# A change to a kernel

A Trainium2 kernel in Tile. Each change is traced through the code before it is run; then its result is given, and at the end why.

## The reference

~~~python
import numpy as np
import jax
import jax.numpy as jnp
def _softmax(x, axis=-1):
    return jax.nn.softmax(x, axis=axis)
def _gelu(x):
    return jax.nn.gelu(x, approximate=True)
def _silu(x):
    return jax.nn.silu(x)
def _sigmoid(x):
    return jax.nn.sigmoid(x)
def _layernorm(x, axis=-1, eps=1e-05):
    m = jnp.mean(x, axis=axis, keepdims=True)
    v = jnp.var(x, axis=axis, keepdims=True)
    return (x - m) / jnp.sqrt(v + eps)
def _scatter_add(tgt, idx, src, axis=0):
    return tgt.at[idx].add(src)
def _segment_sum(src, seg, n):
    return jax.ops.segment_sum(src, seg, n)
kernel_name = 'mk_cond_resid_d1_seqx_r2_0a40cd'
def setup_inputs(seed: int=0):
    np.random.seed(seed)
    _w = jnp.asarray
    def _rec_inputs():
        import jax
        import jax.numpy as jnp
        _rk = jax.random.key(seed)
        x = -0.000125 + 0.9999 * jax.random.normal(jax.random.fold_in(_rk, 1), (8, 512, 512), jnp.float32)
        _lenS = 512 - jax.random.randint(jax.random.fold_in(_rk, 7), (8,), 0, max(1, 512 // 4) + 1, jnp.int32)
        _lenS2 = 512 - jax.random.randint(jax.random.fold_in(_rk, 8), (8,), 0, max(1, 512 // 4) + 1, jnp.int32)
        cond_1024 = -0.00493535 + 1.00056 * jax.random.normal(jax.random.fold_in(_rk, 11), (8, 512), jnp.float32)
        return (x, cond_1024)
    x, cond_1024 = _rec_inputs()
    def _L0_cond_setup():
        import jax, jax.numpy as jnp
        import numpy as np
        INPUT_DIM = 512
        LATENT_DIM = 512
        key = jax.random.key(seed)
        ks = jax.random.split(key, 8)
        B, T = (64, 256)
        concat_dim = INPUT_DIM + LATENT_DIM
        s = lambda fan_in: 1.0 / np.sqrt(fan_in)
        return {'x': jax.random.normal(ks[0], (B, T, INPUT_DIM), dtype=jnp.float32), 'h0': jax.random.normal(ks[1], (B, LATENT_DIM), dtype=jnp.float32), 'w_W': jax.random.uniform(ks[2], (concat_dim, 2 * LATENT_DIM), jnp.float32, -s(concat_dim), s(concat_dim)), 'w_b': jax.random.uniform(ks[3], (2 * LATENT_DIM,), jnp.float32, -s(concat_dim), s(concat_dim)), 'wx_W': jax.random.uniform(ks[4], (INPUT_DIM, LATENT_DIM), jnp.float32, -s(INPUT_DIM), s(INPUT_DIM)), 'wx_b': jax.random.uniform(ks[5], (LATENT_DIM,), jnp.float32, -s(INPUT_DIM), s(INPUT_DIM)), 'wh_W': jax.random.uniform(ks[6], (LATENT_DIM, LATENT_DIM), jnp.float32, -s(LATENT_DIM), s(LATENT_DIM)), 'wh_b': jax.random.uniform(ks[7], (LATENT_DIM,), jnp.float32, -s(LATENT_DIM), s(LATENT_DIM))}
    _L0_cond_all = _L0_cond_setup()
    _L0_cond_in = {k: v for k, v in _L0_cond_all.items() if k in ('w_W', 'w_b', 'wx_W', 'wx_b', 'wh_W', 'wh_b')}
    del _L0_cond_all
    return {'x': x, 'cond_1024': cond_1024, 'L0_cond_w_W': _L0_cond_in['w_W'], 'L0_cond_w_b': _L0_cond_in['w_b'], 'L0_cond_wx_W': _L0_cond_in['wx_W'], 'L0_cond_wx_b': _L0_cond_in['wx_b'], 'L0_cond_wh_W': _L0_cond_in['wh_W'], 'L0_cond_wh_b': _L0_cond_in['wh_b']}
def reference(x, cond_1024, L0_cond_w_W, L0_cond_w_b, L0_cond_wx_W, L0_cond_wx_b, L0_cond_wh_W, L0_cond_wh_b):
    import jax
    import jax.numpy as jnp
    def _L0_cond_ref(x, h0, w_W, w_b, wx_W, wx_b, wh_W, wh_b):
        import jax, jax.numpy as jnp
        import numpy as np
        INPUT_DIM = 512
        LATENT_DIM = 512
        xT = jnp.swapaxes(x, 0, 1)
        def step(h, x_t):
            fused = jax.nn.sigmoid(jnp.concatenate([x_t, h], axis=-1) @ w_W + w_b)
            hidden_state, output_state = jnp.split(fused, 2, axis=-1)
            memory_state = x_t @ wx_W + wx_b + hidden_state * (h @ wh_W + wh_b)
            h_new = output_state * h + (1.0 - output_state) * jnp.tanh(memory_state)
            return (h_new, h_new)
        _, hs = jax.lax.scan(step, h0, xT)
        return jnp.swapaxes(hs, 0, 1)
    x = x + _L0_cond_ref(x, cond_1024, L0_cond_w_W, L0_cond_w_b, L0_cond_wx_W, L0_cond_wx_b, L0_cond_wh_W, L0_cond_wh_b)
    return x
_drawn_inputs = setup_inputs
def setup_inputs(seed=0):
    import zlib
    import numpy as np
    out = dict(_drawn_inputs(seed))
    spreads = {}
    factors = {'L0_cond_w_b': 25.789, 'L0_cond_wx_b': 2.765, 'L0_cond_wh_b': 5.617}
    for name, (base, spread) in spreads.items():
        noise = np.random.default_rng([zlib.crc32(name.encode()), seed]).standard_normal(out[name].shape)
        drawn = base * np.exp(spread * noise) if base else spread * noise
        out[name] = jnp.asarray(drawn.astype(out[name].dtype))
    for name, factor in factors.items():
        out[name] = (out[name] * factor).astype(out[name].dtype)
    return out
~~~

## The kernel

This version passes the check below.

~~~python
from contextlib import ExitStack
import concourse.bass as bass
import concourse.tile as tile
from concourse import mybir
from concourse._compat import with_exitstack
F32 = mybir.dt.float32
BF16 = mybir.dt.bfloat16
AF = mybir.ActivationFunctionType
ALU = mybir.AluOpType
PSUM = bass.MemoryType.PSUM
P = 128
NQ = 4
GS = 4
HS = 12
B = 8
HU = 64
DVE_FILL = 23
IDLE = 3
SYNC = mybir.DependencyInfo(mybir.DependencyClass.Sync, mybir.DependencyReason.DATA)
ORDER = "A0 B0 A1 A2 A3 B1 B2 B3 C0 C1 C2 C3"
FIRST = "A0 A1 A2 A3 x x x x B0 B1 B2 B3 C0 C1 C2 C3"
BANKS = {"A": 192, "B": 128, "C": 64}
W = 384
LO, HI = slice(0, 64), slice(64, 128)
XC = slice(64, 448)
AL, BE, GA, DE = (0, LO), (0, HI), (1, LO), (1, HI)
SLOTS = [
    [("P7", 1), ("E", 1)],
    [("P1", 0), ("P2", 0)],
    [("P1", 1), ("P2", 1)],
    [("P4", 0), ("P3", 0)],
    [("P4", 1), ("P3", 1)],
    [("P5", 0), ("P6", 0)],
    [("P7", 0), ("P6", 1)],
]
SHARE = [384, 384, 384, 384, 288, 288, 288, 288]
XP = {"A": slice(0, 192), "X": slice(192, 320), "C": slice(320, 384), "B": slice(384, 512)}
@with_exitstack
def tile_cond_rnn_residual(
    ctx: ExitStack,
    tc: tile.TileContext,
    x: bass.AP,
    xh: bass.AP,
    xr: bass.AP,
    wx_d: bass.AP,
    wa_d: bass.AP,
    wb_d: bass.AP,
    wb3_d: bass.AP,
    bias_d: bass.AP,
    out: bass.AP,
    TC: int,
):
    nc = tc.nc
    NCH = x.shape[0]
    T = NCH * TC
    NG = T // GS
    LAST = NG // 2 - 1
    const = ctx.enter_context(tc.tile_pool(name="const", bufs=1))
    xin_p = ctx.enter_context(tc.tile_pool(name="xin", bufs=4))
    out_p = ctx.enter_context(tc.tile_pool(name="outp", bufs=3))
    work = ctx.enter_context(tc.tile_pool(name="work", bufs=4))
    psum = ctx.enter_context(tc.tile_pool(name="psum", bufs=1, space=PSUM))
    xins = {}
    NX = NQ * HS * B
    head = const.tile([P, NX + NQ * B], F32, name="head")
    nc.scalar.dma_start(out=head, in_=xh)
    hin = head[:, NX:].rearrange("p (k b) -> p k b", k=NQ)
    def load_part(c, n):
        if c < NCH:
            if c not in xins:
                xins[c] = xin_p.tile([P, 2, NQ, TC * B // 2], F32, tag="xin", name=f"xin_{c}")
            e, k = divmod(n, 2)
            w = TC * B
            nc.sync.dma_start(
                out=xins[c][:, e, 2 * k : 2 * k + 2],
                in_=x[c][:, w * n : w * n + w].rearrange("p (k n) -> p k n", k=2),
            )
    def load_x(c, half=slice(0, 2)):
        if c < NCH:
            if c not in xins:
                xins[c] = xin_p.tile([P, 2, NQ, TC * B // 2], F32, tag="xin", name=f"xin_{c}")
            return nc.sync.dma_start(
                out=xins[c][:, half], in_=x[c].rearrange("p (e k n) -> p e k n", e=2, k=NQ)[:, half]
            ).ins
    def x_of(c, k, t, n):
        if c == 0:
            first, t0 = (head[:, :NX], 0) if t < HS else (rest, HS)
            return first.rearrange("p (k n) -> p k n", k=NQ)[:, k, (t - t0) * B : (t - t0 + n) * B]
        e, t = divmod(t, TC // 2)
        return xins[c][:, e, k, t * B : (t + n) * B]
    rest = const.tile([P, NQ * (TC - HS) * B], F32, name="rest")
    rows4 = const.tile([P, 512], F32, name="rows4")
    nc.vector.memset(rows4, 0.0)
    nc.scalar.dma_start(out=rows4[0:128:32], in_=bias_d)
    wx = const.tile([P, NQ, NQ, 384], F32, name="wx")
    for k in range(NQ):
        nc.sync.dma_start(out=wx[:, k], in_=wx_d[k])
    wa = const.tile([P, NQ, NQ, 192], F32, name="wa")
    for k in range(NQ):
        nc.sync.dma_start(out=wa[:, k], in_=wa_d[k])
    nc.sync.dma_start(out=rest, in_=xr)
    wb = const.tile([P, NQ, NQ, 192], F32, name="wb")
    nc.sync.dma_start(out=wb[:, :3], in_=wb_d)
    nc.sync.dma_start(out=wb[:, 3], in_=wb3_d)
    def wh(bank, k, j):
        return wa[:, k, j] if bank == "A" else wb[:, k, j, {"C": slice(0, 64), "B": slice(64, 192)}[bank]]
    def pair(n, name, rows, slots):
        return const.tile([P, 2, rows, slots], F32, name=name).rearrange("p c n s -> p n c s")
    NH = 2 * GS
    hT = [[pair(n, f"hT{n}{i}", 32, 3) for i in range(NH)] for n in "AB"]
    md0 = [[pair(n, f"md0{n}{i}", 32, 2) for i in range(2)] for n in "AB"]
    md1 = [[pair(n, f"md1{n}{i}", 32, 2) for i in range(2)] for n in "AB"]
    hd0 = [[pair(n, f"hd0{n}{i}", B, 3) for i in range(2)] for n in "AB"]
    zeros = const.tile([P, 512], F32, name="zeros")
    nc.vector.memset(zeros, 0.0)
    none = const.tile([P, 128], BF16, name="none")
    nc.vector.memset(none, 0.0)
    ones = const.tile([P, NQ, 32], F32, name="ones")
    nc.vector.memset(ones, 0.0)
    for j in range(NQ):
        nc.vector.memset(ones[32 * j : 32 * j + 1, j], 1.0)
    nc.scalar.activation(const.tile([P, 1], F32, name="table"), zeros[:, :1], AF.Sigmoid)
    for n, t_ in enumerate(hd0[0] + hd0[1] + md0[0] + md0[1] + hT[0] + hT[1]):
        (nc.vector if n < DVE_FILL else nc.gpsimd).memset(t_, 0.0)
    for t_ in hd0[0] + hd0[1]:
        nc.gpsimd.memset(t_[:, :, :, 1], -1.0)
    idle = const.tile([P, IDLE], F32, name="idle")
    tw = [const.tile([P, 2, 2, W], F32, name=f"tw{n}") for n in range(4)]
    sx = [[const.tile([P, 2, GS * B], F32, name=f"sx{n}{q}") for q in range(2)] for n in range(4)]
    step_bias = const.tile([P, W], F32, name="stepbias")
    both = const.tile([P, W], F32, name="both")
    more = const.tile([P, W], F32, name="more")
    even = const.tile([P, 512], F32, name="even")
    odd = const.tile([P, 512], F32, name="odd")
    def state(hf, i, slot=2):
        s = i % GS
        return hT[hf][i % NH][:, B * s : B * s + B, :, slot]
    ctx.enter_context(tc.manual_schedule())
    cs = psum.tile([P, 512], F32, name="cs")
    wide = [{n: psum.tile([P, 512], F32, name=f"{n}{q}") for n in "AB"} for q in range(2)]
    banks = [
        {"A": wide[q]["A"][:, : BANKS["A"]],
         "B": wide[q]["B"][:, : BANKS["B"]],
         "C": cs[:, HU * q : HU * q + HU]}
        for q in range(2)
    ]
    xps = [psum.tile([P, 512], F32, name=f"xp{q}") for q in range(2)]
    piece = psum.tile([P, 512], F32, name="eps")
    eps = piece[HI, :W]
    def mm(out_, lhsT, rhs, start=False):
        nc.tensor.matmul(
            out_, lhsT, rhs, start=start, stop=False, skip_group_check=True
        )
    for t_ in [cs, banks[0]["A"], banks[0]["B"], banks[1]["A"]]:
        mm(t_, none, none[:, :1].broadcast_to([P, t_.shape[1]]), start=True)
    def warm():
        mm(xps[1], zeros[:, :128], zeros)
    mm(xps[1], zeros[:, :128], zeros, start=True)
    warm()
    bias = const.tile([P, 512], F32, name="bias")
    for hf in range(2):
        for slot in (0, 2):
            nc.vector.tensor_copy(
                state(hf, 0, slot), hin[:, 2 * hf : 2 * hf + 2].rearrange("p c b -> p b c")
            )
    written = {}
    def act(key, out_, in_, func, **kw):
        inst = nc.scalar.activation(out_, in_, func, **kw).ins
        if key in written:
            tc.declare_no_dep(inst, written[key], reason="ordered through VectorE")
        written[key] = inst
        return inst
    def prefill(g):
        c, t0 = divmod(g * GS, TC)
        to = piece if g == 2 else xps[g % 2]
        for k in range(NQ):
            for j in range(NQ):
                mm(to[32 * j : 32 * j + 32, XC], x_of(c, k, t0, GS), wx[:, k, j, :], start=k == 0)
            yield
    def keep(g):
        nc.vector.tensor_tensor(
            source(g)[:, XC], (piece if g == 2 else xps[g % 2])[:, XC], bias[:, XC], ALU.add
        )
    def source(g):
        return xps[g % 2] if g // 2 == LAST else (even, odd)[g % 2]
    def spread(g, names):
        for n in names:
            nc.scalar.copy(banks[g % 2][n], source(g)[:, XP[n]])
    def turn_x(g, hf):
        c0 = XP["X"].start + HU * hf
        nc.vector.transpose(
            md1[hf][g % 2][:, :, :, 1].rearrange("p n c -> p c n"), source(g)[:, c0 : c0 + HU]
        )
    def reg(r, c=XC):
        return xps[r[0]][r[1], c]
    def wx_of(kh, ch):
        return wx[:, 2 * kh : 2 * kh + 2, 2 * ch : 2 * ch + 2]
    def x_half(o, n, kh):
        return x_of(o // 2, slice(2 * kh, 2 * kh + 2), 8 * (o % 2) + GS * n, GS)
    def weight_sum(n, k=slice(0, 2), j=slice(0, 2)):
        a, b = [
            (wx_of(0, 1), wx_of(0, 0)),
            (wx_of(1, 1), tw[0]),
            (wx_of(1, 1), wx_of(0, 1)),
            (wx_of(1, 0), tw[1]),
        ][n]
        nc.vector.tensor_tensor(tw[n][:, k, j], a[:, k, j], b[:, k, j], ALU.subtract)
    def x_sum(o, n):
        t_ = [q[o % 2] for q in sx]
        a, b, op = [
            (x_half(o, 1, 0), x_half(o, 1, 1), ALU.add),
            (t_[0], x_half(o, 0, 0), ALU.subtract),
            (x_half(o, 0, 0), x_half(o, 1, 0), ALU.subtract),
            (x_half(o, 0, 1), t_[1], ALU.subtract),
        ][n]
        nc.gpsimd.tensor_tensor(t_[n], a, b, op)
    def product(o, name, k, c0, c1):
        if not 2 <= o < LAST:
            return
        t_ = [q[o % 2] for q in sx]
        to, lhs, rhs = {
            "P1": (AL, lambda: x_half(o, 0, 0), wx_of(0, 0)),
            "P2": (DE, lambda: t_[0], tw[0]),
            "P3": (BE, lambda: t_[1], tw[1]),
            "P4": (AL, lambda: x_half(o, 0, 1), wx_of(1, 0)),
            "P5": (GA, lambda: t_[2], tw[2]),
            "P6": (BE, lambda: t_[3], wx_of(1, 1)),
            "P7": (GA, lambda: x_half(o, 1, 1), tw[3]),
            "E": (None, lambda: t_[2], tw[2]),
        }[name]
        for j in range(2):
            r = slice(32 * j, 32 * j + 32)
            out_ = eps[r, c0:c1] if to is None else reg(to, slice(XC.start + c0, XC.start + c1))[r]
            mm(out_, lhs()[:, k], rhs[:, k, j, c0:c1], start=to is None and c0 == 0)
    def last_products(g):
        c, t0 = divmod(g * GS, TC)
        for n in range(6):
            at = 256 * n
            while at < 256 * n + 256:
                k, c0 = divmod(at, W)
                c1 = min(W, c0 + 256 * n + 256 - at)
                for j in range(NQ):
                    mm(
                        xps[g % 2][32 * j : 32 * j + 32, XC.start + c0 : XC.start + c1],
                        x_of(c, k, t0, GS),
                        wx[:, k, j, c0:c1],
                    )
                at += c1 - c0
            yield
    def x_step(o, u):
        at = sum((SHARE * 2)[5 : u if u > 4 else u + 8]) - SHARE[5] // 3
        o += 2 if u > 4 else 1
        end = at + SHARE[u]
        while at < end:
            n, c0 = divmod(at, W)
            c1 = min(W, c0 + end - at)
            for pair_, (name, k) in enumerate(SLOTS[n % 7]):
                product(o + n // 7 - (n % 7 == 0 and pair_ == 0), name, k, c0, c1)
            at += c1 - c0
    def take(it, n=None):
        while n is None or n > 0:
            if next(it, it) is it:
                return
            n = None if n is None else n - 1
    first = [prefill(g) for g in range(4)]
    for k in range(NQ):
        for g in range(3):
            take(first[g], 1)
        if k == 0:
            mm(wide[1]["B"], ones.rearrange("p j m -> p (j m)"), rows4, start=True)
            nc.vector.tensor_copy(bias, wide[1]["B"])
            for t_ in (even, odd):
                nc.gpsimd.tensor_copy(t_, bias)
    keep(0)
    spread(0, "ABC")
    for hf in range(2):
        turn_x(0, hf)
    keep(1)
    keep(2)
    weight_sum(2)
    last = [last_products(2 * LAST + n) for n in range(2)]
    pool_done = {}
    for i in range(T):
        g, s = divmod(i, GS)
        c, t = divmod(i, TC)
        ps = banks[g % 2]
        if s == 1 and c > 0:
            load_part(c + 3, t // GS)
        if t == 0:
            ot = out_p.tile([P, TC, NQ, B], F32, tag="ot", name=f"ot_{c}")
        for n in (ORDER if i else FIRST).split():
            if n == "x":
                take(first[3], 1)
                continue
            bank, k = n[0], int(n[1])
            hs = hT[k // 2][i % NH][:, :, k % 2, 2]
            for j in range(NQ):
                mm(ps[bank][32 * j : 32 * j + 32, :], hs, wh(bank, k, j))
        if T - 17 <= i < T - 5:
            take(last[i >= T - 11], 1)
        elif i > 4:
            x_step(*divmod(i, 2 * GS))
        rows = slice(B * s, B * s + B)
        def scan(c_, out_, d0, d1):
            return nc.vector.tensor_tensor_scan(
                *[t_[:, :, c_].rearrange("p n c s -> p (n c s)") for t_ in (out_, d0, d1)],
                0.0,
                ALU.mult,
                ALU.add,
            ).ins
        pa = ps["A"]
        raw = {
            "h": (pa[:, :HU], ps["B"][:, HU:]),
            "z": (pa[:, HU : 2 * HU], ps["C"]),
            "r": (pa[:, 2 * HU :], ps["B"][:, :HU]),
        }
        def turned(n, hf):
            t_ = work.tile([P, 2, 32], F32, tag=f"t{n}{hf}", name=f"t{n}{hf}_{i}")
            inst = nc.vector.transpose(t_.rearrange("p c n -> p (c n)"), raw[n][hf]).ins
            return t_[:, :, rows], inst
        r_done = [None, None]
        h_done = [None, None]
        def turn_r(hf):
            tr, _ = turned("r", hf)
            r_done[hf] = act(
                ("r", hf, g % 2, s),
                md0[hf][g % 2][:, rows, :, 1].rearrange("p n c -> p c n"),
                tr,
                AF.Sigmoid,
            )
        def turn_h(hf):
            inst = nc.vector.transpose(
                md1[hf][g % 2][:, :, :, 0].rearrange("p n c -> p c n"), raw["h"][hf]
            ).ins
            h_done[hf] = inst
            if hf == 0 and i + 1 - NH in pool_done:
                tc.add_manual_dep(inst, pool_done[i + 1 - NH].name, SYNC)
        def turn_z(hf):
            tz, _ = turned("z", hf)
            if hf == 0:
                inst = nc.vector.memset(idle[:, IDLE - 1 :], 0.0).ins
                tc.add_manual_dep(inst, h_done[0].name, SYNC)
            act(
                ("zc", hf, i % 2),
                hd0[hf][i % 2][:, :, :, 2].rearrange("p n c -> p c n"),
                tz,
                AF.Sigmoid,
                scale=-1.0,
            )
        ms = [
            work.tile([P, 2, B, 2], F32, tag=f"m{hf}", name=f"m{hf}_{i}").rearrange("p c n s -> p n c s")
            for hf in range(2)
        ]
        def memory(hf, q):
            c_ = slice(q, q + 1)
            scan(c_, ms[hf], md0[hf][g % 2][:, rows], md1[hf][g % 2][:, rows])
            act(("n", hf, q, i % NH), state(hf, i, 1)[:, :, c_], ms[hf][:, :, c_, 1], AF.Tanh)
        def update(hf, q):
            s1 = (i + 1) % GS
            new = hT[hf][(i + 1) % NH][:, B * s1 : B * s1 + B]
            return scan(slice(q, q + 1), new, hd0[hf][i % 2], hT[hf][i % NH][:, rows])
        turn_r(0)
        turn_h(0)
        turn_z(0)
        memory(0, 0)
        memory(0, 1)
        if i == 0:
            weight_sum(0)
        turn_r(1)
        turn_h(1)
        update(0, 0)
        turn_z(1)
        tc.add_manual_dep(update(0, 1), r_done[1].name, SYNC)
        if i == T - 1:
            nc.gpsimd.tensor_tensor(
                ot[:, t, :2, :].rearrange("p c n -> p n c"),
                x_of(c, slice(0, 2), t, 1).rearrange("p c n -> p n c"),
                state(0, T),
                ALU.add,
            )
        memory(1, 0)
        memory(1, 1)
        update(1, 0)
        update(1, 1)
        for hf in range(2):
            act(("h", hf, (i + 1) % NH), state(hf, i + 1, 0), state(hf, i + 1), AF.Copy)
        if i < 3:
            inst = load_x(i + 1)
            if i == 0:
                tc.add_manual_dep(inst, r_done[1].name, SYNC)
        o, u = divmod(i, 2 * GS)
        nxt, two = o < LAST, o + 2 < LAST
        sums = 0 < o < LAST - 1
        if i in (T - 18, T - 16):
            nc.scalar.copy(xps[0 if i == T - 18 else 1], bias)
        if o == LAST:
            if u == 2:
                spread(2 * o + 1, "AB")
                turn_x(2 * o + 1, 0)
                turn_x(2 * o + 1, 1)
            elif u == 3:
                spread(2 * o + 1, "C")
        elif u == 0:
            if o == 0:
                spread(1, "A")
            if sums:
                nc.scalar.copy(reg(BE), reg(AL))
                nc.scalar.copy(both[LO], reg(DE))
                x_sum(o + 1, 3)
            turn_x(2 * o + 1, 0)
            turn_x(2 * o + 1, 1)
        elif u == 1:
            if sums:
                nc.scalar.copy(more[HI], eps)
            spread(2 * o + 1, "BC" if o == 0 else "AC")
        elif u == 2:
            if sums:
                nc.vector.tensor_tensor(reg(GA), reg(BE), more[HI], ALU.add)
                nc.scalar.copy(even[LO, XC], reg(AL))
            if o:
                spread(2 * o + 1, "B")
        elif u == 3:
            if sums:
                nc.vector.tensor_tensor(odd[HI, XC], reg(GA), both[LO], ALU.add)
                nc.scalar.copy(both[HI], reg(DE))
            if two:
                x_sum(o + 2, 2)
        elif u == 4:
            if o == 0:
                keep(3)
            if two:
                nc.scalar.copy(reg(AL), bias[LO, XC])
                x_sum(o + 2, 0)
        elif u == 5:
            if sums:
                nc.vector.tensor_tensor(even[HI, XC], reg(BE), both[HI], ALU.add)
            if two:
                nc.scalar.copy(reg(DE), step_bias[HI])
        elif u == 6 and nxt:
            spread(2 * o + 2, "AB")
            turn_x(2 * o + 2, 0)
        elif u == 7 and nxt:
            if o:
                nc.scalar.copy(odd[LO, XC], reg(GA))
            spread(2 * o + 2, "C")
            turn_x(2 * o + 2, 1)
            if two:
                x_sum(o + 2, 1)
        if 1 <= i < 9:
            weight_sum(1 if i < 5 else 3, *divmod((i - 1) % 4, 2))
        if i == 2:
            nc.scalar.copy(step_bias[HI], bias[LO, XC])
            nc.gpsimd.tensor_tensor(step_bias[HI], bias[HI, XC], step_bias[HI], ALU.subtract)
        for n in range(IDLE - 1):
            nc.vector.memset(idle[:, n : n + 1], 0.0)
        def add(hf, engine):
            return engine.tensor_tensor(
                ot[:, t, 2 * hf : 2 * hf + 2, :].rearrange("p c n -> p n c"),
                x_of(c, slice(2 * hf, 2 * hf + 2), t, 1).rearrange("p c n -> p n c"),
                state(hf, i + 1),
                ALU.add,
            ).ins
        def store(t0):
            n = NQ * B
            nc.sync.dma_start(
                out=out[c][:, n * t0 : n * (t + 1)],
                in_=ot[:, t0 : t + 1].rearrange("p t k b -> p (t k b)"),
            )
        if i == T - 1:
            add(1, nc.vector)
            store(TC - GS)
            continue
        for hf in (1, 0):
            pool_done[i + 1] = add(hf, nc.gpsimd)
        if s == GS - 1:
            store(t - GS + 1)
            if t == TC - 1:
                xins.pop(c, None)
_OUTS = [((8, 512, 512), "float32")]
def kernel(**inputs):
    import numpy as _np
    import concourse.bacc as _bacc
    import concourse.tile as _tile
    from concourse import mybir as _mybir
    from concourse.bass_utils import run_bass_kernel_spmd as _run
    f = {k: _np.ascontiguousarray(v) for k, v in inputs.items()}
    x = f["x"]
    Bn, T, D = x.shape
    TC = 16
    NCH = T // TC
    c_ = _np.ascontiguousarray
    def units(a):
        a = a.reshape((4, 4, 32) + a.shape[1:])
        a = _np.moveaxis(a, 1, 2)
        return a.reshape((128, 4) + a.shape[3:])
    w, wxm, whm = f["L0_cond_w_W"], f["L0_cond_wx_W"], f["L0_cond_wh_W"]
    wb_, wxb, whb = f["L0_cond_w_b"], f["L0_cond_wx_b"], f["L0_cond_wh_b"]
    def quads(a):
        return a.reshape(-1, 4, 128)
    def cat(*parts):
        return _np.concatenate([quads(a)[:, :, u] for a, u in parts], 2)
    half_a, half_b, both = slice(0, 64), slice(64, 128), slice(0, 128)
    r, z = w[:, :512], w[:, 512:]
    def chunks(a):
        return c_(units(a).swapaxes(0, 1))
    wx_d = chunks(cat((z[:D], half_a), (r[:D], half_a), (wxm, both), (z[:D], half_b), (r[:D], half_b)))
    wa_d = chunks(cat((whm, half_a), (z[D:], half_a), (r[D:], half_a)))
    wb = units(cat((z[D:], half_b), (r[D:], half_b), (whm, half_b)))
    wb_d, wb3_d = c_(wb[:, :3]), c_(wb[:, 3])
    rb, zb = wb_[:512], wb_[512:]
    bias_d = c_(
        cat((whb, half_a), (zb, half_a), (rb, half_a), (wxb, both), (zb, half_b), (rb, half_b), (whb, half_b))[0]
    )
    xd = units(_np.moveaxis(x, 2, 0))
    first, more = (xd[..., n].swapaxes(2, 3).reshape(128, -1) for n in (slice(0, HS), slice(HS, TC)))
    xd = xd.reshape(128, 4, Bn, NCH, 2, TC // 2).transpose(3, 0, 4, 1, 5, 2)
    xd = c_(xd).reshape(NCH, 128, 4 * TC * Bn)
    h0 = units(f["cond_1024"].T).reshape(128, 4 * Bn)
    xh_d = c_(_np.concatenate([first, h0], 1))
    nc = _bacc.Bacc("TRN2", target_bir_lowering=False, num_devices=1)
    arrays, args = {}, []
    for name, a in (
        ("x", xd), ("xh", xh_d), ("xr", c_(more)), ("wx", wx_d), ("wa", wa_d), ("wb", wb_d), ("wb3", wb3_d), ("bias", bias_d),
    ):
        arrays[f"in_{name}_dram"] = a
        args.append(
            nc.dram_tensor(f"in_{name}_dram", a.shape, _mybir.dt.from_np(a.dtype), kind="ExternalInput").ap()
        )
    args.append(nc.dram_tensor("out_0_dram", xd.shape, _mybir.dt.float32, kind="ExternalOutput").ap())
    with _tile.TileContext(nc) as tc:
        tile_cond_rnn_residual(tc, *args, TC)
    o = _run(nc, [arrays], core_ids=[0]).results[0]["out_0_dram"]
    o = o.reshape(NCH, 4, 32, TC, 4, Bn).transpose(5, 0, 3, 1, 4, 2)
    return c_(o).reshape(Bn, T, D)
~~~

## The check

Each version is built for the chip and then run in the instruction-level simulator with its race detector on. The run must end, and the outputs must be finite and agree with the reference within bounds. A version can fail by a data race, a semaphore race, a deadlock, NaN or inf, wrong values, a read of memory that it has not written, or a refusal by the build. The simulator fills memory that was never written with NaN and refuses most reads of bytes that still belong to an earlier tile. Tile gives a tile its slot at its first write; tiles of one tag take their slots in the order in which the code first writes them, while other ready work may be reordered; a deadlock over slots is found when the kernel is built.

## Change 1, to the kernel above

~~~diff
--- before.py
+++ after.py
@@ -21,19 +21,38 @@
 FIRST = "A0 A1 A2 A3 x x x x B0 B1 B2 B3 C0 C1 C2 C3"
 BANKS = {"A": 192, "B": 128, "C": 64}
 W = 384
-LO, HI = slice(0, 64), slice(64, 128)
 XC = slice(64, 448)
-AL, BE, GA, DE = (0, LO), (0, HI), (1, LO), (1, HI)
-SLOTS = [
-    [("P7", 1), ("E", 1)],
-    [("P1", 0), ("P2", 0)],
-    [("P1", 1), ("P2", 1)],
-    [("P4", 0), ("P3", 0)],
-    [("P4", 1), ("P3", 1)],
-    [("P5", 0), ("P6", 0)],
-    [("P7", 0), ("P6", 1)],
-]
-SHARE = [384, 384, 384, 384, 288, 288, 288, 288]
+NB = 96
+SPAN = 32
+FIRST_BLOCK, LAST_BLOCK = 2, 29
+LEAD = 19
+CELLS = [(0, q) for q in (1, 2, 3, 4, 5, 6, 7)] + [(1, q) for q in (4, 1, 2, 3, 5, 6, 7)]
+BIASED = (0, 4)
+WINDOWS = """
+0:1 0:1' 0:2 | 0:3 0:3' 0:2' | 0:5 0:5' 0:4 | 0:7 0:7' 0:4' | 0:6 0:6' 1:1 |
+1:1' 1:2 1:2' | 1:3 1:3' 1:4 | 1:5 1:5' 1:4' | 1:7 1:7' 1:6 | 1:6' 2:1 2:1' |
+2:3 2:3' 2:2 | 2:5 2:5' 2:2' | 2:7 2:7' 2:4 | 2:6 2:6' 2:4' |
+3:1 3:1' 3:2 | 3:3 3:3' 3:2' | 3:5 3:5' 3:4 | 3:7 3:7' 3:4' | 3:6 3:6' 4:1 |
+4:1' 4:2 4:2' | 4:3 4:3' 4:4 | 4:5 4:5' 4:4' | 4:7 4:7' 4:6 | 4:6' 5:1 5:1' |
+5:3 5:3' 5:2 | 5:5 5:5' 5:2' | 5:7 5:7' 5:4 | 5:6 5:6' 5:4' |
+6:1 6:1' 6:2 6:2' | 6:3 6:3' 6:4 6:4' | 6:5 6:5' 6:6 | 6:7 6:7' 6:6'
+""".split("|")
+BETWEEN = {
+    0: "ab0", 1: "bc0 e0", 2: "y22.0", 3: "y11.0 y21.0", 4: "y12.0",
+    5: "ab1", 6: "bc1 e1", 7: "y22.1 y11.1", 8: "y21.1", 9: "y12.1 ab2",
+    10: "bc2 V0", 11: "e2 y22.2", 12: "y21.2 U0", 13: "y12.2 y11.2",
+    14: "ab3 D12.0", 15: "bc3 e3 D11.0", 16: "y22.3", 17: "y11.3 W0", 18: "y12.3 y21.3",
+    19: "ab4 D22.0", 20: "bc4 e4", 21: "y22.4 y11.4", 22: "y21.4 D21.0", 23: "y12.4 ab5",
+    24: "bc5", 25: "e5 y22.5", 26: "y21.5 D11.1", 27: "y12.5 y11.5",
+    28: "ab6 V1", 29: "bc6 e6 U1", 30: "y22.6 y11.6", 31: "y12.6 y21.6",
+    32: "D12.1", 35: "W1", 37: "D22.1", 38: "D21.1",
+}
+TAKEN = {
+    14: "0C", 16: "0A 0B 0x", 17: "0y", 19: "1A 1x", 20: "1C 1y", 21: "1B",
+    24: "2A 2x", 25: "2B", 26: "2C 2y", 27: "3A 3x", 28: "3C 3y", 30: "3B",
+    32: "4A", 33: "4B 4x 4y", 34: "4C", 35: "5x", 36: "5A 5C", 37: "5B 5y",
+    39: "6A", 40: "6B 6x", 42: "6C 6y", 43: "7A 7x", 44: "7C 7y", 45: "7B",
+}
 XP = {"A": slice(0, 192), "X": slice(192, 320), "C": slice(320, 384), "B": slice(384, 512)}
 @with_exitstack
 def tile_cond_rnn_residual(
@@ -54,7 +73,6 @@
     NCH = x.shape[0]
     T = NCH * TC
     NG = T // GS
-    LAST = NG // 2 - 1
     const = ctx.enter_context(tc.tile_pool(name="const", bufs=1))
     xin_p = ctx.enter_context(tc.tile_pool(name="xin", bufs=4))
     out_p = ctx.enter_context(tc.tile_pool(name="outp", bufs=3))
@@ -125,13 +143,16 @@
     for t_ in hd0[0] + hd0[1]:
         nc.gpsimd.memset(t_[:, :, :, 1], -1.0)
     idle = const.tile([P, IDLE], F32, name="idle")
-    tw = [const.tile([P, 2, 2, W], F32, name=f"tw{n}") for n in range(4)]
-    sx = [[const.tile([P, 2, GS * B], F32, name=f"sx{n}{q}") for q in range(2)] for n in range(4)]
-    step_bias = const.tile([P, W], F32, name="stepbias")
-    both = const.tile([P, W], F32, name="both")
-    more = const.tile([P, W], F32, name="more")
-    even = const.tile([P, 512], F32, name="even")
-    odd = const.tile([P, 512], F32, name="odd")
+    tw = [const.tile([P, 2, NQ, 2 * NB], F32, name=f"tw{n}") for n in range(4)]
+    tt = const.tile([P, 7, 4, NQ, NB], F32, name="tt")
+    pair_sums = [const.tile([P, 4, 2, 64], F32, name=f"ps{q}") for q in range(2)]
+    row_sums = [[const.tile([P, 4, 4, 32], F32, name=f"rs{n}{q}") for q in range(2)] for n in range(2)]
+    cells = const.tile([P, 14, 2, 2, NB], F32, name="cells")
+    parts = {n: const.tile([P, 2, 2 * NB], F32, name=f"part{n}") for n in "VUW"}
+    bias_low = const.tile([P, 2, NB], F32, name="biasa")
+    bias_high = const.tile([P, 2, NB], F32, name="biasd")
+    halves = [const.tile([P, 2, NB], F32, name=f"half{n}") for n in range(2)]
+    res = const.tile([P, 4, 512], F32, name="res")
     def state(hf, i, slot=2):
         s = i % GS
         return hT[hf][i % NH][:, B * s : B * s + B, :, slot]
@@ -146,7 +167,6 @@
     ]
     xps = [psum.tile([P, 512], F32, name=f"xp{q}") for q in range(2)]
     piece = psum.tile([P, 512], F32, name="eps")
-    eps = piece[HI, :W]
     def mm(out_, lhsT, rhs, start=False):
         nc.tensor.matmul(
             out_, lhsT, rhs, start=start, stop=False, skip_group_check=True
@@ -172,17 +192,17 @@
         return inst
     def prefill(g):
         c, t0 = divmod(g * GS, TC)
-        to = piece if g == 2 else xps[g % 2]
+        to = home(g)
         for k in range(NQ):
             for j in range(NQ):
                 mm(to[32 * j : 32 * j + 32, XC], x_of(c, k, t0, GS), wx[:, k, j, :], start=k == 0)
             yield
+    def home(g):
+        return piece if g in (2, 6) else xps[g % 2] if g < 8 else (piece, *xps)[g % 3]
     def keep(g):
-        nc.vector.tensor_tensor(
-            source(g)[:, XC], (piece if g == 2 else xps[g % 2])[:, XC], bias[:, XC], ALU.add
-        )
+        nc.vector.tensor_tensor(res[:, g % 4, XC], home(g)[:, XC], bias[:, XC], ALU.add)
     def source(g):
-        return xps[g % 2] if g // 2 == LAST else (even, odd)[g % 2]
+        return res[:, g % 4]
     def spread(g, names):
         for n in names:
             nc.scalar.copy(banks[g % 2][n], source(g)[:, XP[n]])
@@ -191,48 +211,132 @@
         nc.vector.transpose(
             md1[hf][g % 2][:, :, :, 1].rearrange("p n c -> p c n"), source(g)[:, c0 : c0 + HU]
         )
-    def reg(r, c=XC):
-        return xps[r[0]][r[1], c]
-    def wx_of(kh, ch):
-        return wx[:, 2 * kh : 2 * kh + 2, 2 * ch : 2 * ch + 2]
-    def x_half(o, n, kh):
-        return x_of(o // 2, slice(2 * kh, 2 * kh + 2), 8 * (o % 2) + GS * n, GS)
-    def weight_sum(n, k=slice(0, 2), j=slice(0, 2)):
+    def outer_weights(kh, ch):
+        return wx[:, 2 * kh : 2 * kh + 2, :, 2 * NB * ch : 2 * NB * ch + 2 * NB]
+    def operand(q):
+        return {1: outer_weights(0, 0), 4: outer_weights(1, 0), 6: outer_weights(1, 1),
+                2: tw[0], 3: tw[1], 5: tw[2], 7: tw[3]}[q]
+    def weight_sum(n, k=slice(0, 2), j=slice(0, 2 * NB)):
         a, b = [
-            (wx_of(0, 1), wx_of(0, 0)),
-            (wx_of(1, 1), tw[0]),
-            (wx_of(1, 1), wx_of(0, 1)),
-            (wx_of(1, 0), tw[1]),
+            (outer_weights(0, 1), outer_weights(0, 0)),
+            (outer_weights(1, 1), tw[0]),
+            (outer_weights(1, 1), outer_weights(0, 1)),
+            (outer_weights(1, 0), tw[1]),
         ][n]
-        nc.vector.tensor_tensor(tw[n][:, k, j], a[:, k, j], b[:, k, j], ALU.subtract)
+        nc.vector.tensor_tensor(tw[n][:, k, :, j], a[:, k, :, j], b[:, k, :, j], ALU.subtract)
+    def block_sum(q, n):
+        w_, t_ = operand(q), tt[:, q - 1]
+        low, high = slice(0, NB), slice(NB, 2 * NB)
+        a, b = [
+            (w_[:, 0, :, high], w_[:, 0, :, low]),
+            (w_[:, 1, :, high], t_[:, 0]),
+            (w_[:, 1, :, high], w_[:, 0, :, high]),
+            (w_[:, 1, :, low], t_[:, 1]),
+        ][n]
+        nc.vector.tensor_tensor(t_[:, n], a, b, ALU.subtract)
+    pieces = [(weight_sum, 1, k, j) for k in range(2) for j in range(2)]
+    for q in range(1, 7):
+        pieces += [(block_sum, q, n) for n in range(4)]
+    pieces += [(weight_sum, 3, k, j) for k in range(2) for j in range(2)]
+    pieces += [(block_sum, 7, n) for n in range(4)]
+    def weight_piece():
+        if pieces:
+            f, *a = pieces.pop(0)
+            f(*a) if f is block_sum else f(a[0], a[1], slice(NB * a[2], NB * a[2] + NB))
+    def quarters(o):
+        return xins[o].rearrange("p e (h k) n -> p (e h) k n", h=2)
     def x_sum(o, n):
-        t_ = [q[o % 2] for q in sx]
+        own = pair_sums[o % 2]
+        if n < 4:
+            t_ = xins[o]
+            a, b, op = [
+                (t_[:, 1, 0:2], t_[:, 1, 2:4], ALU.add),
+                (own[:, 0], t_[:, 0, 0:2], ALU.subtract),
+                (t_[:, 0, 0:2], t_[:, 1, 0:2], ALU.subtract),
+                (t_[:, 0, 2:4], own[:, 1], ALU.subtract),
+            ][n]
+            nc.gpsimd.tensor_tensor(own[:, n], a, b, op)
+            return
+        kind, n = divmod(n - 4, 4)
+        t_, to = (quarters(o), own)[kind], row_sums[kind][o % 2]
+        low, high = slice(0, 32), slice(32, 64)
         a, b, op = [
-            (x_half(o, 1, 0), x_half(o, 1, 1), ALU.add),
-            (t_[0], x_half(o, 0, 0), ALU.subtract),
-            (x_half(o, 0, 0), x_half(o, 1, 0), ALU.subtract),
-            (x_half(o, 0, 1), t_[1], ALU.subtract),
+            (t_[:, :, 0, high], t_[:, :, 1, high], ALU.add),
+            (to[:, 0], t_[:, :, 0, low], ALU.subtract),
+            (t_[:, :, 0, low], t_[:, :, 0, high], ALU.subtract),
+            (t_[:, :, 1, low], to[:, 1], ALU.subtract),
         ][n]
-        nc.gpsimd.tensor_tensor(t_[n], a, b, op)
-    def product(o, name, k, c0, c1):
-        if not 2 <= o < LAST:
-            return
-        t_ = [q[o % 2] for q in sx]
-        to, lhs, rhs = {
-            "P1": (AL, lambda: x_half(o, 0, 0), wx_of(0, 0)),
-            "P2": (DE, lambda: t_[0], tw[0]),
-            "P3": (BE, lambda: t_[1], tw[1]),
-            "P4": (AL, lambda: x_half(o, 0, 1), wx_of(1, 0)),
-            "P5": (GA, lambda: t_[2], tw[2]),
-            "P6": (BE, lambda: t_[3], wx_of(1, 1)),
-            "P7": (GA, lambda: x_half(o, 1, 1), tw[3]),
-            "E": (None, lambda: t_[2], tw[2]),
-        }[name]
-        for j in range(2):
-            r = slice(32 * j, 32 * j + 32)
-            out_ = eps[r, c0:c1] if to is None else reg(to, slice(XC.start + c0, XC.start + c1))[r]
-            mm(out_, lhs()[:, k], rhs[:, k, j, c0:c1], start=to is None and c0 == 0)
-    def last_products(g):
+        nc.gpsimd.tensor_tensor(to[:, n], a, b, op)
+    def x_operand(o, q, name):
+        kind, n = {1: (0, 0), 4: (0, 1), 7: (0, 3), 2: (1, 0), 3: (1, 1), 5: (1, 2), 6: (1, 3)}[q]
+        t_ = (quarters(o), pair_sums[o % 2])[kind][:, n]
+        if name in (1, 4, 7):
+            return {1: t_[:, 0, 0:32], 4: t_[:, 1, 0:32], 7: t_[:, 1, 32:64]}[name]
+        return row_sums[kind][o % 2][:, {2: 0, 3: 1, 5: 2, 6: 3}[name], n]
+    def w_operand(q, name):
+        w_ = operand(q)
+        if name in (1, 4, 6):
+            return {1: w_[:, 0, :, 0:NB], 4: w_[:, 1, :, 0:NB], 6: w_[:, 1, :, NB:]}[name]
+        return tt[:, q - 1, {2: 0, 3: 1, 5: 2, 7: 3}[name]]
+    def region(r, half=None):
+        bank, c = {"a": (0, 0), "d": (0, 1), "b": (1, 0), "c": (1, 1)}[r]
+        c = XC.start + 2 * NB * c
+        if half is None:
+            return xps[bank][:, c : c + 2 * NB]
+        return xps[bank][:, c + NB * half : c + NB * half + NB]
+    def window(o, n):
+        for item in WINDOWS[n].split():
+            p, name = item.split(":")
+            p, half, name = int(p), int(name.endswith("'")), int(name[0])
+            d, q = CELLS[2 * p + half]
+            to = region({1: "a", 4: "a", 3: "b", 6: "b", 5: "c", 7: "c", 2: "d"}[name], half)
+            lhs, rhs = x_operand(o + d, q, name), w_operand(q, name)
+            for j in range(NQ):
+                mm(
+                    to[32 * j : 32 * j + 32], lhs, rhs[:, j],
+                    start=name == 1 and half == 0,
+                )
+    def cell(d, q):
+        return cells[:, CELLS.index((d, q))].rearrange("p g j n -> p g (j n)")
+    def between(what):
+        if what[0] == "y":
+            g, j, p = int(what[1]) - 1, int(what[2]) - 1, int(what[4])
+            to = cells[:, 2 * p : 2 * p + 2, g, j]
+            v = lambda r: region(r).rearrange("p (h n) -> p h n", h=2)
+            if j:
+                nc.vector.tensor_tensor(to, v("bc"[g]), halves[p % 2], ALU.add)
+            elif p in BIASED:
+                nc.vector.tensor_tensor(to, v("ac"[g]), bias_low, ALU.add)
+            else:
+                nc.scalar.copy(to, v("ac"[g]))
+        elif what[:2] in ("ab", "bc"):
+            nc.scalar.copy(region(what[1]), region(what[0]))
+        elif what[0] == "e":
+            p = int(what[1])
+            to, v = halves[p % 2], region("d").rearrange("p (h n) -> p h n", h=2)
+            if p in BIASED:
+                nc.vector.tensor_tensor(to, v, bias_high, ALU.add)
+            else:
+                nc.scalar.copy(to, v)
+        else:
+            d = int(what[-1])
+            if what[0] == "D":
+                g, c = int(what[1]) - 1, XC.start + 2 * NB * (int(what[2]) - 1)
+                to = res[:, 2 * g : 2 * g + 2, c : c + 2 * NB]
+            else:
+                to = parts[what[0]]
+            a, b = {
+                "V": (cell(d, 1), cell(d, 3)), "U": (parts["V"], cell(d, 2)), "W": (parts["V"], cell(d, 5)),
+                "D11": (cell(d, 1), cell(d, 4)), "D12": (parts["U"], cell(d, 6)),
+                "D21": (parts["W"], cell(d, 7)), "D22": (parts["W"], cell(d, 2)),
+            }[what[:3] if what[0] == "D" else what[0]]
+            nc.vector.tensor_tensor(to, a, b, ALU.add)
+    def blocks(i):
+        for o in range(0, T // TC, 2):
+            n = i - (TC * o - LEAD)
+            if -13 <= n < 48:
+                yield o, n
+    def plain(g):
         c, t0 = divmod(g * GS, TC)
         for n in range(6):
             at = 256 * n
@@ -241,22 +345,13 @@
                 c1 = min(W, c0 + 256 * n + 256 - at)
                 for j in range(NQ):
                     mm(
-                        xps[g % 2][32 * j : 32 * j + 32, XC.start + c0 : XC.start + c1],
+                        home(g)[32 * j : 32 * j + 32, XC.start + c0 : XC.start + c1],
                         x_of(c, k, t0, GS),
                         wx[:, k, j, c0:c1],
+                        start=at == 0,
                     )
                 at += c1 - c0
             yield
-    def x_step(o, u):
-        at = sum((SHARE * 2)[5 : u if u > 4 else u + 8]) - SHARE[5] // 3
-        o += 2 if u > 4 else 1
-        end = at + SHARE[u]
-        while at < end:
-            n, c0 = divmod(at, W)
-            c1 = min(W, c0 + end - at)
-            for pair_, (name, k) in enumerate(SLOTS[n % 7]):
-                product(o + n // 7 - (n % 7 == 0 and pair_ == 0), name, k, c0, c1)
-            at += c1 - c0
     def take(it, n=None):
         while n is None or n > 0:
             if next(it, it) is it:
@@ -269,8 +364,8 @@
         if k == 0:
             mm(wide[1]["B"], ones.rearrange("p j m -> p (j m)"), rows4, start=True)
             nc.vector.tensor_copy(bias, wide[1]["B"])
-            for t_ in (even, odd):
-                nc.gpsimd.tensor_copy(t_, bias)
+            for n in range(4):
+                nc.gpsimd.tensor_copy(res[:, n], bias)
     keep(0)
     spread(0, "ABC")
     for hf in range(2):
@@ -278,7 +373,18 @@
     keep(1)
     keep(2)
     weight_sum(2)
-    last = [last_products(2 * LAST + n) for n in range(2)]
+    takes = {}
+    tail = TC * (LAST_BLOCK + 1) - LEAD
+    for g in range(4, 8):
+        for n in range(6):
+            takes.setdefault(1 + 3 * (g - 4) + n // 2, []).append(g)
+    for n in range(48):
+        takes.setdefault(tail + n * 42 // 48, []).append(4 * (LAST_BLOCK + 1) + n // 6)
+    chunks_of = {g: plain(g) for v in takes.values() for g in v}
+    kept = {v[-1]: i for i, v in takes.items()}
+    for i, v in takes.items():
+        for g in v:
+            kept[g] = i
     pool_done = {}
     for i in range(T):
         g, s = divmod(i, GS)
@@ -296,10 +402,11 @@
             hs = hT[k // 2][i % NH][:, :, k % 2, 2]
             for j in range(NQ):
                 mm(ps[bank][32 * j : 32 * j + 32, :], hs, wh(bank, k, j))
-        if T - 17 <= i < T - 5:
-            take(last[i >= T - 11], 1)
-        elif i > 4:
-            x_step(*divmod(i, 2 * GS))
+        for ahead in takes.get(i, ()):
+            take(chunks_of[ahead], 1)
+        for o, n in blocks(i):
+            if FIRST_BLOCK <= o <= LAST_BLOCK and 0 <= n < SPAN:
+                window(o, n)
         rows = slice(B * s, B * s + B)
         def scan(c_, out_, d0, d1):
             return nc.vector.tensor_tensor_scan(
@@ -388,69 +495,36 @@
             inst = load_x(i + 1)
             if i == 0:
                 tc.add_manual_dep(inst, r_done[1].name, SYNC)
-        o, u = divmod(i, 2 * GS)
-        nxt, two = o < LAST, o + 2 < LAST
-        sums = 0 < o < LAST - 1
-        if i in (T - 18, T - 16):
-            nc.scalar.copy(xps[0 if i == T - 18 else 1], bias)
-        if o == LAST:
-            if u == 2:
-                spread(2 * o + 1, "AB")
-                turn_x(2 * o + 1, 0)
-                turn_x(2 * o + 1, 1)
-            elif u == 3:
-                spread(2 * o + 1, "C")
-        elif u == 0:
-            if o == 0:
-                spread(1, "A")
-            if sums:
-                nc.scalar.copy(reg(BE), reg(AL))
-                nc.scalar.copy(both[LO], reg(DE))
-                x_sum(o + 1, 3)
-            turn_x(2 * o + 1, 0)
-            turn_x(2 * o + 1, 1)
-        elif u == 1:
-            if sums:
-                nc.scalar.copy(more[HI], eps)
-            spread(2 * o + 1, "BC" if o == 0 else "AC")
-        elif u == 2:
-            if sums:
-                nc.vector.tensor_tensor(reg(GA), reg(BE), more[HI], ALU.add)
-                nc.scalar.copy(even[LO, XC], reg(AL))
-            if o:
-                spread(2 * o + 1, "B")
-        elif u == 3:
-            if sums:
-                nc.vector.tensor_tensor(odd[HI, XC], reg(GA), both[LO], ALU.add)
-                nc.scalar.copy(both[HI], reg(DE))
-            if two:
-                x_sum(o + 2, 2)
-        elif u == 4:
-            if o == 0:
-                keep(3)
-            if two:
-                nc.scalar.copy(reg(AL), bias[LO, XC])
-                x_sum(o + 2, 0)
-        elif u == 5:
-            if sums:
-                nc.vector.tensor_tensor(even[HI, XC], reg(BE), both[HI], ALU.add)
-            if two:
-                nc.scalar.copy(reg(DE), step_bias[HI])
-        elif u == 6 and nxt:
-            spread(2 * o + 2, "AB")
-            turn_x(2 * o + 2, 0)
-        elif u == 7 and nxt:
-            if o:
-                nc.scalar.copy(odd[LO, XC], reg(GA))
-            spread(2 * o + 2, "C")
-            turn_x(2 * o + 2, 1)
-            if two:
-                x_sum(o + 2, 1)
-        if 1 <= i < 9:
-            weight_sum(1 if i < 5 else 3, *divmod((i - 1) % 4, 2))
+        for ahead, at in kept.items():
+            if at == i:
+                keep(ahead)
+        for o, n in blocks(i):
+            if FIRST_BLOCK <= o <= LAST_BLOCK:
+                for what in BETWEEN.get(n, "").split():
+                    between(what)
+                for d, first_n in ((0, -12), (1, 2)):
+                    if 0 <= n - first_n < 12:
+                        x_sum(o + d, n - first_n)
+        for o, n in blocks(i):
+            for what in TAKEN.get(n, "").split():
+                ahead = 4 * o + int(what[0])
+                if ahead == 0:
+                    continue
+                if what[1] in "xy":
+                    turn_x(ahead, "xy".index(what[1]))
+                else:
+                    spread(ahead, what[1])
+        if i == 1:
+            keep(3)
+        if i:
+            weight_piece()
+            weight_piece()
         if i == 2:
-            nc.scalar.copy(step_bias[HI], bias[LO, XC])
-            nc.gpsimd.tensor_tensor(step_bias[HI], bias[HI, XC], step_bias[HI], ALU.subtract)
+            low = [bias[:, XC.start + NB * n : XC.start + NB * n + NB] for n in range(4)]
+            for n in range(2):
+                half = (bias_low, bias_high)[n]
+                nc.gpsimd.tensor_copy(half[:, 0], low[n])
+                nc.gpsimd.tensor_tensor(half[:, 1], low[2 + n], low[n], ALU.subtract)
         for n in range(IDLE - 1):
             nc.vector.memset(idle[:, n : n + 1], 0.0)
         def add(hf, engine):
~~~

### Trace

1. Hunks in order.
 - Constants: `WINDOWS`, `BETWEEN`, `TAKEN`, `CELLS` replace `SLOTS`, `SHARE` and the register names.
 - Const pool: `tw` is reshaped; `tt`, `pair_sums`, `row_sums`, `cells`, `parts`, `bias_low`, `bias_high`, `halves` and `res` replace the old sums and `even`/`odd`.
 - `home`, `keep` and `source` route group results into `res[:, g % 4]`.
 - `weight_sum`, `block_sum`, `x_sum`, `window` and `between` form a two-level Winograd product in `xps`; `plain` is a direct product.
 - The loop schedules these with `takes`, `kept` and `blocks`. PSUM tiles remain eight: `cs`, four wide, two `xps`, `piece`.

2. SBUF bytes per partition.
 - head 1664, rest 512, rows4 2048, wx 24576, wa and wb 24576: 53376.
 - hT 16×768 = 12288, md0 and md1 4096, hd0 768: 70528.
 - zeros 2048, none 256, ones 512, table and idle 64 padded: 73408.
 - tw 24576, tt 7·4·4·96·4 = 43008: 140992. pair_sums 4096, row_sums 8192, cells 21504: 174784.
 - parts 4608, biases 1536, halves 1536, res 8192, bias 2048: 192704.
 - xin 8192, outp 6144, work 4×(4×256+2×128) = 5120: 212160.
 The Trainium skill gives about 208 KiB usable, about 212,800 bytes. The remainder is about 650 bytes; padding small tiles to 128 bytes would cost 448 more. It fits, narrowly.

3. Is the algebra right? Outer x sums are A21+A22, that minus A11, A11−A21, and A12 minus the second; `row_sums` repeats this. Weights are B12−B11, B22−T1, B22−B12 and B21−T2. Then V = 1+3, U = V+2, W = V+5, D11 = 1+4, D12 = U+6, D21 = W+7, D22 = W+2. The negated T4 makes the plus in D21 correct. Bias enters cells 1 and 2 only (`BIASED = (0, 4)` gives cells (0,1),(0,2) and (1,1),(1,2)), the second as high minus low, so each quadrant gets its own bias once.

4. Are weight pieces ready? There are 4+24+4+4 = 36, popped two per step from i = 1, finished at i = 18. For o = 2, n = i−13. Pair 0, which begins with window 0 at i = 13, needs q 1 and 2, pieces 4 to 11, popped by i = 6. `tw[0]` is written at i = 0 and `tw[2]` before the loop.

5. x sums. For d = 0 they run at n = −12 to −1, i = 1 to 12 for o = 2; `load_x(2)` precedes them at i = 1. For d = 1 they run at n = 2 to 13, and the first d = 1 cell, `3:1'`, is in window 14. The next block overwrites parity-0 sums at this block's n = 20, after the last d = 0 window 18; parity-1 sums at n = 34, after window 31. For o = 4, chunk 4 is loaded at i = 17 to 29 and first summed at 33.

6. PSUM written-bits. `start=name == 1 and half == 0` clears bank xp0, holding regions a and d. Half 1 of product 1 and product 2 then overwrite, and product 4 accumulates on a. Could a clear hit an unfinished a? `0:4'` is in window 3 and `1:1` in window 4; the other pairs also finish 4 first. Bank xp1 never gets a window start, yet 3, 5, 6 and 7 must add to data written by ScalarE. `plain(7)` starts xp1 and writes all of XC, leaving its bits set; no later start there occurs before i = 461. The skill says ScalarE writes leave bits alone, so the additions hold.

7. Region lifetimes. Pair 0: after window 0 `ab0`; after 1 `bc0 e0`; after 2 `y22` before product 7; after 3 `y11 y21`; after 4 `y12`. Pair 1's a begins at window 4, after `y11.0`; `ab1` is at 5, after `y12.0`. Middle: `y12.3 y21.3` at 18 precede `ab4` at 19 and `bc4` at 20. Last pair: windows 28 to 31 end with `y12.6 y21.6` at 31, before the next block's n = 0. Halves alternate by p % 2 and each is consumed before reuse.

8. Combines. V0 at n = 10 follows pair 1 at 9; D12.0 at 14 follows pair 2 at 13; D21.0 at 22 follows pair 3 at 18; V1 at 28 follows pair 5 at 27; D12.1 at 32 follows pair 6. W1 and the D's end at 38, before the next V0 at 42, and cells 8 to 13 are not rewritten before n = 53.

9. `TAKEN` windows. Group a starts at n = 4a+19, so bank writes must lie in 4a+14 to 4a+18. a = 0 uses 14 to 17; a = 1 19 to 21; a = 3 27 to 30; a = 5 35 to 37; a = 7 43 to 45. Each read follows its D: `0C` after D12.0 at 14, `2A` after D21.0 at 22, `4A` after D11.1 at 26, `6A` after D21.1 at 38. D11.1 overwrites columns last read by `1A 1x` at 19. Columns 0 to 64 and 448 to 512 come from the Pool copies of `bias` into `res`.

10. Ends. Early: keep(3) is at i = 1 after its four `x` slots at i = 0; keeps 4 to 7 at 3, 6, 9, 12; groups 1, 2, 3 finish reading `res` at 2, 7, 11. Late: tail = 461, the step after window 31 of o = 28. keep(120) at 465 follows `4C` at 463; keep(123) at 481 follows 474; keep(127) at 502 precedes `7A` at 504. `plain` starts its bank at `at == 0`, and columns 320 to 448 overwrite on cleared bits.

11. Slots. Chunk c+3 takes chunk c−1's slot at step 16c+1; the last window use of c−1 is no later than 16c−4 and its last add is at 16c−1. All accessors come earlier in the written order, so no cycle appears.

12. Legality. Each VectorE add has at most one PSUM input (`v(...)` with halves or bias). Pool touches SBUF only. Inputs all start at partition 0. All products have K = 128, those of `window` with 32 × 96 quadrant outputs, so no row tiles meet in a bank. `(e h)` merges since 256 = 2·128. The act waits and manual dependencies are untouched.

13. Weighing. The riskiest new access is the accumulation on ScalarE-seeded b and c in xp1, closed by `start=at == 0` in `plain(7)` covering XC. The remaining doubts are the about 650 spare bytes and the rounding of two Winograd levels in fp32. The forecast is a pass.

Verdict before the run: it passes the check (chance of passing: 83 in 100).

### Result

The version passed the check.

## Why change 1 passed

A near version gave wrong values:

~~~text
output 0 (8, 512, 512): relative error 8.181e-02 (under 2e-2 is asked for); farthest at (4, 495, 278): -0.8353849053382874 for 0.6628574132919312
~~~

From that version to this one:

~~~diff
--- before.py
+++ after.py
@@ -403,6 +403,6 @@
             for j in range(NQ):
                 mm(ps[bank][32 * j : 32 * j + 32, :], hs, wh(bank, k, j))
-        for g in takes.get(i, ()):
-            take(chunks_of[g], 1)
+        for ahead in takes.get(i, ()):
+            take(chunks_of[ahead], 1)
         for o, n in blocks(i):
             if FIRST_BLOCK <= o <= LAST_BLOCK and 0 <= n < SPAN:
@@ -496,7 +496,7 @@
             if i == 0:
                 tc.add_manual_dep(inst, r_done[1].name, SYNC)
-        for g, at in kept.items():
+        for ahead, at in kept.items():
             if at == i:
-                keep(g)
+                keep(ahead)
         for o, n in blocks(i):
             if FIRST_BLOCK <= o <= LAST_BLOCK:
@@ -508,11 +508,11 @@
         for o, n in blocks(i):
             for what in TAKEN.get(n, "").split():
-                g = 4 * o + int(what[0])
-                if g == 0:
+                ahead = 4 * o + int(what[0])
+                if ahead == 0:
                     continue
                 if what[1] in "xy":
-                    turn_x(g, "xy".index(what[1]))
+                    turn_x(ahead, "xy".index(what[1]))
                 else:
-                    spread(g, what[1])
+                    spread(ahead, what[1])
         if i == 1:
             keep(3)
~~~

`g, s = divmod(i, GS)` is read after the new loops: `turn_r`, `turn_h` and `memory` are closures that pick `md0[hf][g % 2]` and `md1[hf][g % 2]` when called. The change adds a loop over groups between that assignment and those calls. It is harmless because the loop variable is `ahead`, so `g` stays the current group.

The near version wrote `for g in takes.get(i, ())`. After it, `g` is the group being computed ahead. `ps` had already been chosen, so the matmul banks stay right, but the scan takes slot 1 of `md1` from the other parity, which holds another group's input term. The parities differ at i = 7 (`g` 6, true 1), at 10 and 11 (`g` 7, true 2), and again in the tail. At i = 495, n = 39 is taken, since 461 + 39·42//48 = 495; `g` becomes 120 + 39//6 = 126 where 495//4 = 123. The message's farthest point is at time 495. Values stay finite because both buffers are written.

The deciding rule is Python's: a `for` target rebinds the enclosing name and closures see the latest value. It comes from the code. That this step's mix-up produced the farthest error is likely, not separately run.

On a chip. No chip run of this version is shown, and a pass in the simulator leaves that open.

The trace in hindsight. The forecast was right, but no step examined the name `g`, the fault that the near version's run exposed. Steps 6, 9 and 10 carried the verdict with the `xps` bits and the `res` timetable. Recounted: 212160 bytes with about 650 spare, 36 weight pieces ending at i = 18, keeps at 465, 481 and 502. The result settles two doubts for this check: the build found room, and the rounding of two product levels stays within bounds. Padding of small tiles in step 2 was a guess. The bit behaviour in step 6 rests on the Trainium skill's PSUM page.

To carry over. When a change inserts a Python loop into a step body, check that its target does not rebind a name, such as a group index, that closures called later in the same step still read.
